# A change to a kernel

A Trainium2 kernel in raw Bass. Each change is traced through the code before it is run; then its result is given, and at the end why.

## The inputs

From the reference program:

~~~python
kernel_name = 'mk_macaron_d1_jaxref_r8_c8e553'
~~~

The reference program's inputs, by name, type and shape:

~~~text
L0_attn_x: float32 [4, 1024, 128]
L0_attn_W_disp: float32 [128, 256]
L0_attn_W_val: float32 [128, 128]
L0_attn_rel_pos_emb: float32 [64, 16]
L0_attn_W_strain: float32 [16, 16]
L0_attn_W_pos: float32 [16, 16]
L0_attn_W_bond: float32 [16, 1]
L0_attn_W_dmg: float32 [16, 16]
L0_attn_b_dmg: float32 [16]
L0_attn_W_dmg_out: float32 [16, 1]
L0_attn_b_dmg_out: float32 [1]
L0_attn_W_cproj: float32 [128, 128]
L0_ffn_rms_w: float32 [128]
L0_ffn_gate_w: float32 [8, 128]
L0_ffn_W1: float32 [8, 128, 512]
L0_ffn_b1: float32 [8, 512]
L0_ffn_W2: float32 [8, 512, 128]
L0_ffn_b2: float32 [8, 128]
~~~

## The kernel

This version passes the check below. Parts that the changes do not touch are left out, as marked.

~~~python
import concourse.bass as bass
from concourse import mybir
from contextlib import ExitStack
def prog(nc, x, W_disp, W_val, rel_pos_emb, W_strain, W_pos, W_bond, W_dmg, b_dmg, W_dmg_out,
         b_dmg_out, W_cproj, rms_w, gate_w, W1, b1, W2, b2, out):
    fp32 = mybir.dt.float32
    i32 = mybir.dt.int32
    u32 = mybir.dt.uint32
    ALU = mybir.AluOpType
    ACT = mybir.ActivationFunctionType
    AX = mybir.AxisListType
    B, T, D = x.shape
    HORIZON, BD = rel_pos_emb.shape
    H = W_disp.shape[1] // BD
    HS = D // H
    P = 128
    TILES = B * T // P
    TB = T // P
    HH = P // BD
    HALVES = H // HH
    BANK = 512
    NB = T // BANK
    OFFS = 16
    GROUPS = HORIZON // OFFS
    PAD = 16
    LTW = GROUPS * T + HORIZON
    BANDW = P + HORIZON
    LN_EPS = 1e-5
    RMS_EPS = 1e-6
    E, _, FF = W1.shape
    FC = FF // P
    SORTED = TILES + E
    UNROLL = 8
    LOOPS = SORTED // UNROLL - 1
    UNITS = 2 * B
    QUADS = 16
    SKEWS = 16
    ctx = ExitStack()
    with ctx:
        def sb(name, shape, dt=fp32):
            return ctx.enter_context(nc.sbuf_tensor(name, shape, dt))
        def pb(name, cols):
            return ctx.enter_context(nc.psum_tensor(name, [P, cols], fp32))
        def sem(name):
            return ctx.enter_context(nc.semaphore(name))
        def window(first, dims):
            return bass.AP(tensor=first.tensor, offset=first.offset, ap=[first.ap[0]] + dims)
        X = sb("X", [P, TILES, D])
        YT = sb("YT", [P, B * T])
        A = [sb(f"A{i}", [P, 4, T]) for i in range(4)]
        DQ, BQ = A[0:2], A[2:4]
        DPAD = [sb(f"DPAD{i}", [P, PAD + T]) for i in range(2)]
        SPAD = sb("SPAD", [P, PAD + T])
        LTF = [sb("LT0", [P, LTW]), sb("LT1", [P, LTW])]
        LT = [lt[:, 0:GROUPS * T].rearrange("p (g t) -> p g t", g=GROUPS) for lt in LTF]
        R = sb("R", [P, 4 * T + 4 * HH * HORIZON + 2 * 2 * HH * BANDW])
        WFF = R
        W1S = R[:, 0:E * FF].rearrange("p (e f) -> p e f", e=E)
        W2AT = E * FF
        W2S = R[:, W2AT:W2AT + E * FF].rearrange("p (e c d) -> p e c d", e=E, c=FC)
        SPAREAT = 2 * E * FF
        SPARE = R[:, SPAREAT:SPAREAT + UNROLL * (D + 1)]
        SPAREN = SPARE.rearrange("p (n d) -> p n d", d=D + 1)
        LTSF = R[:, 0:GROUPS * T]
        LTS = LTSF.rearrange("p (g s) -> p g s", g=GROUPS)
        WT = [R[:, GROUPS * T + i * HH * HORIZON:GROUPS * T + (i + 1) * HH * HORIZON].rearrange(
            "p (h j) -> p h j", h=HH) for i in range(4)]
        BWAT = GROUPS * T + 4 * HH * HORIZON
        BWF = [R[:, BWAT + i * 2 * HH * BANDW:BWAT + (i + 1) * 2 * HH * BANDW].rearrange(
            "p (i c) -> p i c", i=2) for i in range(2)]
        BW = [bw.rearrange("p i (h c) -> p i h c", h=HH) for bw in BWF]
        VGAP = 48
        VF = sb("V", [P, TB * 4 * VGAP])
        V = VF[:, :].rearrange("p (n q c) -> p n q c", n=TB, q=4)
        RD = sb("RD", [P, T])
        SPREAD = RD[:, :].rearrange("p (n j h) -> p n j h", j=OFFS, h=HH)
        M4 = sb("M4", [P, GROUPS, TB, HH])
        M8 = sb("M8", [P, TB, HH])
        UID = LTF[0][:, 0:TILES * (D + 1)].rearrange("p (n d) -> p n d", d=D + 1)
        U = UID[:, :, 0:D]
        YG = LTF[1][:, 0:TILES * D].rearrange("p (n d) -> p n d", d=D)
        B1S = YT
        B2S = RD
        AF = [A[i // 2][:, 2 * (i % 2):2 * (i % 2) + 2, :].rearrange("p i t -> p (i t)") for i in range(8)]
        NSQ = [AF[6][:, 0:T].rearrange("p (n d) -> p n d", d=D),
               AF[7][:, 0:T].rearrange("p (n d) -> p n d", d=D)]
        UT = [AF[2][:, 0:T], AF[3][:, 0:T]]
        GT = [AF[5][:, i * TILES * E:(i + 1) * TILES * E].rearrange("p (n e) -> p n e", e=E)
              for i in range(8)]
        XS = [AF[4][:, i * (D + 1):(i + 1) * (D + 1)] for i in range(UNROLL)]
        XST = [AF[6][:, i * P:(i + 1) * P] for i in range(2)]
        HB = [AF[7][:, i * FF:(i + 1) * FF] for i in range(2)]
        HS_ = [AF[0][:, i * FF:(i + 1) * FF] for i in range(2)]
        HST = [AF[1][:, i * FF:(i + 1) * FF] for i in range(2)]
        YB = [AF[6][:, (2 + i) * D:(3 + i) * D] for i in range(4)]
        STAT = AF[4][:, 1040:1040 + 6 * TILES].rearrange("p (k n) -> p k n", k=6)
        POS = AF[4][:, 1232:1264].bitcast(u32)
        SCORE = AF[4][:, 1264:1296]
        SMALL = AF[4][:, 1296:1344].rearrange("p (k e) -> p k e", k=6)
        CNTI = AF[4][:, 1344:1352].bitcast(i32)
        EIDF = AF[4][:, 1352:1392]
        EID = AF[4][:, 1392:1432].bitcast(i32)
        ONES = AF[4][:, 1536:1536 + P]
        TRI = AF[4][:, 1664:1664 + P]
        COLS = sb("COLS", [P, E + 1])
        GATEW = sb("GATEW", [P, E])
        IT = sb("IT", [P, 4], i32)
        ITF = sb("ITF", [P, 4])
        COL = sb("COL", [P, 128])
        CMASK = sb("CMASK", [P, HORIZON + 48])
        IDENT = sb("IDENT", [P, P])
        SELROW = sb("SELROW", [P, P])
        WSEL = sb("WSEL", [P, 2, 4, 32])
        BDMG = sb("BDMG", [P, 1])
        BOUTH = sb("BOUTH", [P, 1])
        PCOL = sb("PCOL", [P, HORIZON])
        G0 = sb("G0", [P, 2])
        F = sb("F", [P, HALVES, 2, P])
        WVAL = sb("WVAL", [P, D])
        WC = sb("WC", [P, HALVES, D])
        scratch = AF[0].bitcast(i32)
        COLI = scratch[:, 0:128]
        COLSI = scratch[:, 128:256]
        COLBI = scratch[:, 256:384]
        CMI = scratch[:, 384:384 + HORIZON + 48]
        COLH = AF[1][:, 0:128]
        COLB = AF[1][:, 128:256]
        WDISP = AF[7][:, T:T + HALVES * P]
        WDT = AF[7][:, T + 2 * P:T + 4 * P].rearrange("p (h c) -> p h c", h=HALVES)
        BDW = AF[7][:, T + 4 * P:T + 6 * P].rearrange("p (k c) -> p k c", k=2)
        ROWS = AF[6][0:E + 1, T:T + D]
        WREP = AF[6][:, T + 128:T + 160].rearrange("p (k c) -> p k c", k=2)
        REL = AF[6][0:HORIZON, T + 160:T + 176]
        RELT = AF[6][0:BD, T + 176:T + 240]
        WPOS = AF[6][0:BD, T + 240:T + 256]
        WPOSR = AF[6][0:BD, T + 256:T + 384].rearrange("p (h c) -> p h c", h=HH)
        WCOL = AF[6][:, T + 384:T + 386]
        BOUT = AF[6][:, T + 386:T + 387]
        CT = pb("CT", T)
        ACC = [pb("ACC0", T), pb("ACC1", T)]
        SP, SD, SB = CT, ACC[0], ACC[1]
        MX = [pb("MX0", BANK), pb("MX1", BANK)]
        xs_d = nc.dram_tensor("sorted_tokens", (SORTED * P, D + 1), fp32, kind="Internal").ap()
        ys_d = nc.dram_tensor("expert_outputs", (B * T + UNROLL * P, D), fp32, kind="Internal").ap()
        flat_d = nc.dram_tensor("exponentials", (P, LTW), fp32, kind="Internal").ap()
        band_d = nc.dram_tensor("band", (TB, P, HH * BANDW), fp32, kind="Internal").ap()
# ... lines 147 to 178 left out
        y_loaded = [sem(f"y_loaded{i}") for i in range(B)]
        x_arrived = [sem(f"x_arrived{i}") for i in range(UNROLL)]
        y_stored = [sem(f"y_stored{i}") for i in range(4)]
        x_turned = sem("x_turned")
# ... lines 183 to 194 left out
        g0_ready = sem("g0_ready")
        band_cleared = sem("band_cleared")
        bond_proj_done = sem("bond_proj_done")
        damage_proj_done = sem("damage_proj_done")
# ... lines 199 to 204 left out
        d_used = sem("d_used")
        b_used = sem("b_used")
        tanh_done = sem("tanh_done")
        logits_ready = sem("logits_ready")
        max_turned = sem("max_turned")
        max_part = sem("max_part")
        max_final = sem("max_final")
        max_done = sem("max_done")
        max_spread = sem("max_spread")
        shifted = sem("shifted")
        exp_done = sem("exp_done")
        flat_written = sem("flat_written")
        skewed = sem("skewed")
        v_done = sem("v_done")
        v_ready = sem("v_ready")
        den_done = sem("den_done")
        recip_done = sem("recip_done")
        lts_turned = sem("lts_turned")
        wt_ready = sem("wt_ready")
        band_written = [sem(f"band_written{i}") for i in range(4)]
        bw_loaded = [sem(f"bw_loaded{i}") for i in range(2)]
        num_done = sem("num_done")
        o_ready = sem("o_ready")
        cproj_done = sem("cproj_done")
        x_added = sem("x_added")
        out_stored = sem("out_stored")
        def known(u):
            return isinstance(u, int)
        def lag(m):
            return OFFS * (m // 4) + m % 4
        def negated(m):
            return m % 4 == 3
        def columns(m, half):
            return slice(max(lag(m), half * BANK), (half + 1) * BANK)
        def later(sem_name, engine, ph, i, c, back):
            if ph > 0 or not isinstance(i, int) or UNROLL * i + c - back >= 0:
                engine.wait_ge(sem_name, ph * SORTED + UNROLL * i + c - back + 1)
        def slots(engine, slot):
            for i in (0, None, LOOPS):
                held = {}
                if i is None:
                    with engine.Fori(1, LOOPS) as i:
                        for c in range(1, UNROLL + 1):
                            slot(i, c, held)
                else:
                    for c in range(1 if i else -2, UNROLL + 1):
                        slot(i, c, held)
        def inside(i, c):
            return not isinstance(i, int) or 0 <= UNROLL * i + c < SORTED
        def experts_of(engine, i, c, held):
            for t in (c + 1, c - 1):
                if inside(i, t) and t not in held:
                    held[t] = engine.value_load(EID[0:1, bass.ds(UNROLL * i + t, 1)], min_val=0, max_val=E - 1)
            return held.get(c + 1), held.get(c - 1)
        block = ctx.enter_context(nc.Block())
        WL = 16 * (1 + 5 * HH + 4 + 2 * HH)
        @block.sync
        def _(sp):
            for b in range(B):
                sp.dma_start(X[:, b * TB:(b + 1) * TB, :],
                             x[b].rearrange("(n p) d -> p n d", p=P)).then_inc(x_loaded[b], 16)
                if b == 0:
                    sp.dma_start(ROWS[0:E, :], gate_w).then_inc(rows_loaded, 16)
                    sp.dma_start(ROWS[E:E + 1, :], rms_w.unsqueeze(0)).then_inc(rows_loaded, 16)
            sp.wait_ge(spare_ready, 1)
            def clear_sorted():
                sp.dma_start(xs_d.rearrange("(g p n) d -> p g (n d)", p=P, n=UNROLL),
                             SPARE.unsqueeze(1).broadcast_to([P, SORTED // UNROLL, UNROLL * (D + 1)])
                             ).then_inc(xs_cleared, 16)
            def load_experts():
                sp.dma_start(W1S, W1.rearrange("e d f -> d e f")).then_inc(ffn_loaded, 16)
                for e in range(E):
                    sp.dma_start(W2S[:, e, :, :], W2[e].rearrange("(c f) d -> f c d", c=FC)
                                 ).then_inc(ffn_loaded, 16)
                sp.dma_start(B1S[:, :], b1.rearrange("e f -> (e f)").partition_broadcast(P)
                             ).then_inc(ffn_loaded, 16)
                sp.dma_start(B2S[:, :], b2.rearrange("e d -> (e d)").partition_broadcast(P)
                             ).then_inc(ffn_loaded, 16)
            clear_sorted()
            load_experts()
            sp.dma_start(WDISP, W_disp).then_inc(w_loaded, 16)
            for h in range(HH):
                rows = slice(h * BD, (h + 1) * BD)
                sp.dma_start(WREP[rows, 0, :], W_strain).then_inc(w_loaded, 16)
                sp.dma_start(WREP[rows, 1, :], W_dmg).then_inc(w_loaded, 16)
                sp.dma_start(WCOL[rows, 0:1], W_bond).then_inc(w_loaded, 16)
                sp.dma_start(WCOL[rows, 1:2], W_dmg_out).then_inc(w_loaded, 16)
                sp.dma_start(BDMG[rows, :], b_dmg.unsqueeze(1)).then_inc(w_loaded, 16)
            sp.dma_start(REL, rel_pos_emb).then_inc(w_loaded, 16)
            sp.dma_start(WPOS, W_pos).then_inc(w_loaded, 16)
# ... lines 295 to 297 left out
            for hh in range(HALVES):
                for h in range(HH):
                    row = 32 * (h % 4) + 16 * (h // 4)
                    first = (hh * HH + h) * HS
                    sp.dma_start(WC[row:row + HS, hh, :], W_cproj[first:first + HS, :]).then_inc(w_loaded, 16)
            def sorted_tiles(ph):
                sp.wait_ge(scattered, 16 * TILES * (ph + 1))
                for c in range(UNROLL):
                    sp.dma_start(XS[c], xs_d[c * P:(c + 1) * P, :]).then_inc(x_arrived[c], 16)
                with sp.Fori(0, LOOPS) as i:
                    for c in range(UNROLL):
                        sp.wait_ge(y_stored[c % 4], 16 * ((SORTED // 4) * ph + 2 * i + c // 4 + 1))
                        sp.dma_start(XS[c], xs_d[bass.ds((UNROLL * i + UNROLL + c) * P, P), :]
                                     ).then_inc(x_arrived[c], 16)
                for k in range(4):
                    sp.wait_ge(y_stored[k], 16 * (SORTED // 4) * (ph + 1))
                for b in range(B):
                    sp.dma_start(YG[:, b * TB:(b + 1) * TB, :],
                                 ys_d[b * T:(b + 1) * T, :].rearrange("(n p) d -> p n d", p=P)
                                 ).then_inc(y_loaded[b], 16)
            sorted_tiles(0)
            clear_sorted()
            sp.dma_start(band_d.rearrange("n s c -> s n c"),
                         VF[:, :].unsqueeze(1).broadcast_to([P, TB, HH * BANDW])).then_inc(band_cleared, 16)
            def bands(v, hh):
                sp.wait_ge(exp_done, v + 1)
                if not (known(v) and v == 0):
                    sp.wait_ge(lts_turned, TB * v)
                sp.dma_start(flat_d, LTF[hh][:, :]).then_inc(flat_written, 16)
                sp.wait_ge(flat_written, 16 * (v + 1))
                skew = bass.AP(tensor=flat_d.tensor, offset=0,
                               ap=[[HH * LTW + 1, OFFS], [LTW, HH], [T + OFFS, GROUPS], [1, T]])
                sp.dma_start(LTS, skew).then_inc(skewed, 16)
                for op in ("w0", "w1", "w2", "w3", "r0", "w4", "w5", "r1", "w6", "w7", "r2", "r3"):
                    n = int(op[1])
                    if op[0] == "w":
                        sp.wait_ge(wt_ready, TB * v + n + 1)
                        to = bass.AP(tensor=band_d.tensor, offset=n * P * HH * BANDW,
                                     ap=[[HH * BANDW + 1, P], [BANDW, HH], [1, HORIZON]])
                        sp.dma_start(to, WT[n % 4]).then_inc(band_written[n % 4], 16)
                    else:
                        for blk in (2 * n, 2 * n + 1):
                            sp.wait_ge(band_written[blk % 4], 16 * (2 * v + blk // 4 + 1))
                        if not (known(v) and v == 0 and n < 2):
                            sp.wait_ge(num_done, 4 * v + n - 1)
                        if known(v) and v == 0 and n == 0:
                            sp.wait_ge(xs_cleared, 32)
                        sp.dma_start(BWF[n % 2], band_d[2 * n:2 * n + 2].rearrange("i s c -> s i c")
                                     ).then_inc(bw_loaded[n % 2], 16)
            def store(b):
                sp.wait_ge(ffn_added, B + b + 1)
                sp.dma_start(out[b].rearrange("(n p) d -> p n d", p=P),
                             X[:, b * TB:(b + 1) * TB, :]).then_inc(out_stored, 16)
            for v in range(UNITS):
                bands(v, v % 2)
            sp.wait_ge(num_done, 4 * UNITS)
            sp.wait_ge(x_added, 2 * UNITS)
            load_experts()
            sorted_tiles(1)
            for b in range(B):
                store(b)
            sp.wait_ge(out_stored, 16 * B)
        @block.gpsimd
        def _(pool):
# ... lines 362 to 365 left out
            pool.iota(COLBI, [[1, 8], [0, 16]], base=0, channel_multiplier=0).then_inc(pool_const, 1)
            pool.iota(CMI, [[1, HORIZON + 48]], base=-48, channel_multiplier=0).then_inc(pool_const, 1)
            pool.wait_ge(spare_cleared, 1)
            pool.iota(SPAREN[:, :, D:D + 1].bitcast(i32), [[P, UNROLL]], base=B * T, channel_multiplier=1
                      ).then_inc(spare_ready, 1)
            def scatter(ph):
                pool.wait_ge(norm_ready, 2 * B * ph + 1)
                pool.iota(UID[:, :, D:D + 1].bitcast(i32), [[P, TILES]], base=0, channel_multiplier=1
                          ).then_inc(numbered, 1)
                pool.wait_ge(numbered, ph + 1)
                pool.wait_ge(route_ready, ph + 1)
                pool.wait_ge(xs_cleared, 16 * (ph + 1))
                for n in range(TILES):
                    pool.indirect_dma_start(
                        out=xs_d, out_offset=bass.IndirectOffsetOnAxis(POS[:, n:n + 1], 0),
                        in_=UID[:, n, :], in_offset=None).then_inc(scattered, 16)
            def outputs(ph):
                for t in range(SORTED):
                    pool.wait_ge(y_ready, SORTED * ph + t + 1)
                    pool.indirect_dma_start(
                        out=ys_d, out_offset=bass.IndirectOffsetOnAxis(XS[t % UNROLL][:, D:D + 1].bitcast(u32), 0),
                        in_=YB[t % 4], in_offset=None).then_inc(y_stored[t % 4], 16)
            scatter(0)
            outputs(0)
            def difference(u, hh, m):
                if m == 0:
                    pool.wait_ge(dpad_ready, 2 * u + 2)
                if not (known(u) and u == 0 and m < 2):
                    pool.wait_ge(d_used, QUADS * u + m - 1)
                lo = lag(m)
                n = 3 if m == 0 else 4
                past = window(DPAD[hh][:, PAD - 12:PAD - 11], [[4, n], [1, T - lo]])
                now = window(DPAD[hh][:, PAD + lo:PAD + lo + 1], [[0, n], [1, T - lo]])
                one, other = (now, past) if negated(m) else (past, now)
                pool.tensor_tensor(DQ[m % 2][:, 0:n, lo:T], one, other, ALU.subtract).then_inc(diff_d, 1)
            for u in (0, 1):
# ... lines 402 to 410 left out
        def _(act):
            def squares(r, b):
                act.wait_ge(norm_centred, B * r + b + 1)
                act.activation(NSQ[b % 2], U[:, b * TB:(b + 1) * TB, :], ACT.Square).then_inc(norm_squares, 1)
            def roots(r, b):
                act.wait_ge(norm_args, B * r + b + 1)
                cols = slice(b * TB, (b + 1) * TB)
                act.activation(STAT[:, 5, cols], STAT[:, 2, cols], ACT.Sqrt).then_inc(norm_roots, 1)
            def norm(r, after):
                for b in range(B + 2):
                    if b < B:
                        squares(r, b)
                    if 1 <= b <= B:
                        roots(r, b - 1)
                    if b >= 2:
                        after(b - 2)
            def evacuate(ph, b):
                act.wait_ge(u_transposed, 2 * B * ph + b + 1)
                if b >= 2:
                    act.wait_ge(gate_logits, B * ph + b - 1)
                act.activation(UT[b % 2], ACC[b % 2][:, :], ACT.Copy).then_inc(u_evacuated, 1)
# ... lines 432 to 434 left out
                def slot(i, c, held):
                    if inside(i, c + 1):
                        later(biased, act, ph, i, c + 1, 0)
                        later(h_turned, act, ph, i, c + 1, 2)
                        act.activation(HS_[(c + 1) % 2], HB[(c + 1) % 2], ACT.Silu).then_inc(silu_done, 1)
                    if inside(i, c):
                        later(h_turned, act, ph, i, c, 0)
                        later(down_done, act, ph, i, c, 2)
                        act.activation(HST[c % 2], ACC[0][:, (c % 2) * BANK:(c % 2 + 1) * BANK], ACT.Copy
                                       ).then_inc(ht_ready, 1)
# ... lines 445 to 448 left out
            def tokens(b):
                act.wait_ge(u_transposed, B + b + 1)
                act.activation(YT[:, b * T:(b + 1) * T], ACC[b % 2][:, :], ACT.Copy).then_inc(yt_ready, 1)
            norm(1, tokens)
            act.wait_ge(weights_ready, 6)
            act.activation(G0[:, 0:1], BDMG[:, :], ACT.Gelu).then_inc(g0_ready, 1)
            act.activation(G0[:, 1:2], PCOL[:, HORIZON - 1:HORIZON], ACT.Gelu).then_inc(g0_ready, 1)
            def gelu_damage(u, m):
                act.wait_ge(diff_d, QUADS * u + m + 1)
                quad = DQ[m % 2][:, 0:3 if m == 0 else 4, lag(m):T]
                act.activation(quad, quad, ACT.Gelu, bias=BDMG[:, :], scale=-1.0 if negated(m) else 1.0
                               ).then_inc(gelu_d, 1)
            def gelu_bond(u, m):
                act.wait_ge(diff_b, QUADS * u + m + 1)
                quad = BQ[m % 2][:, 0:3 if m == 0 else 4, lag(m):T]
                act.activation(quad, quad, ACT.Gelu).then_inc(gelu_b, 1)
            def damage(u, hh, jg):
                act.wait_ge(d_used, QUADS * u + 4 * jg + 4)
                if jg == 0 and not (known(u) and u < 2):
                    act.wait_ge(skewed, SKEWS * (u - 1))
                    act.wait_ge(den_done, 2 * (u - 1))
                act.activation(LT[hh][:, jg, :], SD[:, :], ACT.Tanh, bias=BOUTH[:, :], scale=0.5
                               ).then_inc(tanh_done, 1)
            def exponentials(v, hh):
                act.wait_ge(shifted, 2 * v + 2)
                act.activation(LT[hh][:, :, :], LT[hh][:, :, :], ACT.Exp).then_inc(exp_done, 1)
            def unit(u, hh, v):
                for m in range(QUADS):
                    gelu_damage(u, m)
                    gelu_bond(u, m)
                    if m % 4 == 3:
                        damage(u, hh, m // 4)
                    if m == 2 and v is not None:
                        exponentials(v, 1 - hh)
# ... lines 483 to 500 left out
        def _(dve):
            dve.memset(WC[:, :, :], 0.0).then_inc(dve_const, 1)
            dve.memset(VF[:, :], 0.0).then_inc(dve_const, 1)
            dve.memset(LTF[0][:, TILES * (D + 1):LTW], 0.0).then_inc(dve_const, 1)
            dve.memset(LTF[1][:, GROUPS * T:LTW], 0.0).then_inc(dve_const, 1)
            done = [4]
            def step(ins):
                ins.then_inc(dve_const, 1)
                done[0] += 1
                dve.wait_ge(dve_const, done[0])
# ... lines 511 to 520 left out
            def attention_constants():
# ... lines 522 to 544 left out
                for kind in range(2):
                    step(dve.tensor_tensor(BDW[:, kind, :].rearrange("p (h c) -> p h c", c=BD),
                                           COLB.rearrange("p (h c) -> p h c", c=BD),
                                           WREP[:, kind, :].unsqueeze(1).broadcast_to([P, HH, BD]), ALU.mult))
                dve.tensor_copy(WPOSR, WPOS.unsqueeze(1).broadcast_to([BD, HH, BD])).then_inc(consts_ready, 1)
                dve.wait_ge(pe_const, 2)
                dve.tensor_copy(RELT, MX[0][0:BD, 0:HORIZON]).then_inc(weights_ready, 1)
                dve.wait_ge(pe_const, 3)
                dve.tensor_copy(WDT.rearrange("p h c -> p (h c)"), MX[1][:, 0:HALVES * P]).then_inc(weights_ready, 1)
                dve.wait_ge(pe_const, 4)
                dve.tensor_copy(PCOL[:, :], MX[0][:, 0:HORIZON]).then_inc(weights_ready, 1)
                dve.wait_ge(pe_const, 5)
                dve.tensor_copy(F[:, :, :, :].rearrange("p h k c -> p (h k c)"), MX[1][:, :]).then_inc(weights_ready, 1)
            def wide(row, b):
                return STAT[:, row, b * TB:(b + 1) * TB].unsqueeze(2).broadcast_to([P, TB, D])
            def norm(r, rms, arrive):
                for b in range(B + 1):
                    if b < B:
                        arrive(b)
                        norm_centre(r, b)
                    if b > 0:
                        norm_scale(r, b - 1, rms)
            def norm_centre(r, b):
                tiles = slice(b * TB, (b + 1) * TB)
                n = B * r + b + 1
                dve.tensor_reduce(STAT[:, 0, tiles], X[:, tiles, :], AX.X, ALU.add).then_inc(norm_sums, 1)
                dve.wait_ge(norm_sums, n)
                dve.tensor_scalar(STAT[:, 1, tiles], STAT[:, 0, tiles], 1.0 / D, None, ALU.mult
                                  ).then_inc(norm_means, 1)
                dve.wait_ge(norm_means, n)
                dve.tensor_tensor(U[:, tiles, :], X[:, tiles, :], wide(1, b), ALU.subtract
                                  ).then_inc(norm_centred, 1)
# ... lines 577 to 600 left out
            def rstep(ins):
                ins.then_inc(route_steps, 1)
                routed[0] += 1
                dve.wait_ge(route_steps, routed[0])
            def spread(table):
                return table.unsqueeze(2).broadcast_to([P, TILES, E])
# ... lines 607 to 686 left out
            def add_outputs(ph, b):
                dve.wait_ge(y_loaded[b], 16 * (ph + 1))
                for n in range(b * TB, (b + 1) * TB):
                    last = dve.scalar_tensor_tensor(X[:, n, :], YG[:, n, :], SCORE[:, n:n + 1], X[:, n, :],
                                                    ALU.mult, ALU.add)
                last.then_inc(ffn_added, 1)
                dve.wait_ge(ffn_added, B * ph + b + 1)
            def copy_damage(u, hh, half):
                dve.wait_ge(damage_proj_done, 2 * u + half + 1)
                if not (known(u) and u < 2):
                    dve.wait_ge(diff_d, QUADS * (u - 1))
                at = PAD + half * BANK
                bank = MX[half] if known(u) and u == 0 else MX[1]
                dve.tensor_copy(DPAD[hh][:, at:at + BANK], bank[:, :]).then_inc(dpad_ready, 1)
            def copy_bond(u):
                dve.wait_ge(bond_proj_done, u + 1)
                dve.tensor_copy(SPAD[:, PAD:PAD + T], SP[:, :]).then_inc(spad_ready, 1)
                dve.wait_ge(spad_ready, u + 1)
            def difference(u, m):
                if not (known(u) and u == 0 and m < 2):
                    dve.wait_ge(b_used, QUADS * u + m - 1)
                lo = lag(m)
                for i in range(3 if m == 0 else 4):
                    back = 4 * (3 - i)
                    j = lo + back
                    last = dve.scalar_tensor_tensor(
                        BQ[m % 2][:, i, lo:T], SPAD[:, PAD - back:PAD - back + T - lo],
                        PCOL[:, HORIZON - 1 - j:HORIZON - j], SP[:, lo:T], ALU.add, ALU.subtract)
                last.then_inc(diff_b, 1)
            def logits(u, hh, jg):
                dve.wait_ge(tanh_done, 4 * u + jg + 1)
                dve.wait_ge(b_used, QUADS * u + 4 * jg + 4)
                dve.scalar_tensor_tensor(LT[hh][:, jg, :], LT[hh][:, jg, :], -5.0, SB[:, :], ALU.mult, ALU.add
                                         ).then_inc(logits_ready, 1)
            def maxima(u, jg, half):
                dve.wait_ge(max_turned, 8 * u + 2 * jg + half + 1)
                bank = MX[0] if jg == 2 else MX[half]
                dve.tensor_reduce(M4[:, jg, half * 4:half * 4 + 4, :],
                                  bank[:, :].rearrange("p (n j h) -> p n h j", n=4, h=HH), AX.X, ALU.max
                                  ).then_inc(max_part, 1)
            def out_rows(v, half):
                dve.wait_ge(num_done, 4 * v + 2 * half + 2)
                dve.wait_ge(recip_done, 2 * v + half + 1)
                cols = slice(half * BANK, (half + 1) * BANK)
                dve.tensor_tensor(RD[:, cols], MX[half][:, :], RD[:, cols], ALU.mult).then_inc(o_ready, 1)
            def add_x(v, vb, half):
                dve.wait_ge(cproj_done, 2 * v + half + 1)
                first = vb * TB + half * TB // 2
                xs = X[:, first:first + TB // 2, :]
                dve.tensor_tensor(xs, xs, MX[half][:, :].rearrange("p (n d) -> p n d", d=D), ALU.add
                                  ).then_inc(x_added, 1)
            def task(m, hh, v, vb, u=None, nxt=False):
                if v is not None:
                    if m == 0:
# ... lines 741 to 746 left out
                        dve.wait_ge(max_final, v + 1)
                        dve.tensor_reduce(SPREAD, M8[:, :, :].unsqueeze(2).unsqueeze(4).broadcast_to(
                            [P, TB, OFFS, HH, 1]), AX.X, ALU.max).then_inc(max_done, 1)
                    if m == 1:
                        lt = LT[1 - hh]
                        for half in range(2):
                            dve.wait_ge(max_spread, 2 * v + half + 1)
                            cols = slice(half * BANK, (half + 1) * BANK)
                            dve.tensor_tensor(lt[:, :, cols], lt[:, :, cols],
                                              window(MX[half][:, 0:1], [[0, GROUPS], [1, BANK]]), ALU.subtract
                                              ).then_inc(shifted, 1)
                    if m == 2:
                        dve.wait_ge(v_done, v + 1)
                        if known(v) and v == 0:
                            dve.wait_ge(band_cleared, 16)
                        vals = MX[0][:, :].rearrange("p (n r q e) -> p n r q e", n=TB, r=2, q=4)
                        for r in range(2):
                            last = dve.tensor_copy(V[:, :, :, 32 * r:32 * r + HS], vals[:, :, r, :, :])
                        last.then_inc(v_ready, 1)
                if m in (2, 3) and nxt:
                    copy_damage(u + 1, 1 - hh, m - 2)
                if v is not None:
                    if m in (3, 4):
                        half = m - 3
                        dve.wait_ge(den_done, 2 * v + half + 1)
                        dve.reciprocal(RD[:, half * BANK:(half + 1) * BANK], MX[half][:, :]).then_inc(recip_done, 1)
                    if 6 <= m <= 9:
                        for blk in (2 * (m - 6), 2 * (m - 6) + 1):
                            dve.wait_ge(lts_turned, TB * v + blk + 1)
                            if not (known(v) and v == 0 and blk < 4):
                                dve.wait_ge(band_written[blk % 4], 16 * (2 * v + blk // 4))
                            dve.tensor_copy(WT[blk % 4], MX[blk % 2][:, :].rearrange("p (j h) -> p h j", h=HH)
                                            ).then_inc(wt_ready, 1)
                    if m == 11:
                        out_rows(v, 0)
                    if m == 12:
                        add_x(v, vb, 0)
                if u is not None:
                    if m in (5, 10):
                        for half in range(2):
                            maxima(u, m // 10, half)
                    if m in (13, 14):
                        maxima(u, 2, m - 13)
                if v is not None:
                    if m == 14:
                        out_rows(v, 1)
                    if m == 15:
                        add_x(v, vb, 1)
            def unit(u, hh, v, vb, v2, vb2, nxt):
                copy_bond(u)
                difference(u, 0)
                if v2 is not None:
                    task(15, 1 - hh, v2, vb2)
                for m in range(1, QUADS):
                    if m % 4 == 1 and m > 1:
                        logits(u, hh, m // 4 - 1)
                    if m == 1 and v is not None:
                        logits(v, 1 - hh, 3)
                    difference(u, m)
                    task(m - 1, hh, v, vb, u, nxt)
            norm(0, True, lambda b: dve.wait_ge(x_loaded[b], 16))
            route(0)
            attention_constants()
            experts(0)
            norm(1, False, lambda b: add_outputs(0, b))
            for half in range(2):
                copy_damage(0, 0, half)
            for u in range(UNITS):
                v = u - 1 if u > 0 else None
                v2 = u - 2 if u > 1 else None
                unit(u, u % 2, v, (u - 1) // 2, v2, (u - 2) // 2, u < UNITS - 1)
            task(15, 1, UNITS - 2, B - 1)
            logits(UNITS - 1, 1, 3)
            for m in range(QUADS):
                task(m, 0, UNITS - 1, B - 1)
                if m == 1:
                    for b in range(B):
# ... lines 824 to 827 left out
                        if b > 0:
                            norm_scale(2, b - 1, True)
            dve.wait_ge(x_added, 2 * UNITS)
            norm_centre(2, B - 1)
            norm_scale(2, B - 1, True)
            route(1)
            experts(1)
            for b in range(B):
                add_outputs(1, b)
        @block.tensor
        def _(pe):
            pe.wait_ge(consts_ffn, 1)
# ... lines 840 to 842 left out
            def attention_constants():
                pe.wait_ge(consts_ready, 1)
                pe.wait_ge(w_loaded, WL)
                pe.transpose(MX[0][0:BD, 0:HORIZON], REL[:, :], IDENT[0:HORIZON, 0:HORIZON]).then_inc(pe_const, 1)
                for hh in range(HALVES):
                    last = pe.transpose(MX[1][:, hh * P:(hh + 1) * P], WDISP[:, hh * P:(hh + 1) * P], IDENT[:, :])
                last.then_inc(pe_const, 1)
                pe.wait_ge(weights_ready, 4)
                pe.matmul(MX[0][:, 0:HORIZON], WPOSR[:, :, :].rearrange("p h c -> p (h c)"), RELT[:, :],
                          start=True, stop=True).then_inc(pe_const, 1)
                for hh in range(HALVES):
                    for kind in range(2):
# ... lines 855 to 859 left out
            def turn(r, b):
                pe.wait_ge(norm_ready, B * r + b + 1)
                for n in range(TB):
                    last = pe.transpose(ACC[b % 2][:, n * P:(n + 1) * P], U[:, b * TB + n, :], IDENT[:, :])
                last.then_inc(u_transposed, 1)
            def gate(ph, b):
                if b >= 2:
                    pe.wait_ge(u_evacuated, B * ph + b - 1)
                turn(2 * ph, b)
                pe.wait_ge(u_evacuated, B * ph + b + 1)
                for n in range(TB):
                    at = (b * TB + n) * E
                    last = pe.matmul(CT[:, at:at + E], UT[b % 2][:, n * P:(n + 1) * P], GATEW[:, :],
                                     start=True, stop=True)
                last.then_inc(gate_logits, 1)
            def ffn(ph):
# ... lines 876 to 884 left out
                def slot(i, c, held):
                    e_up, e_down = experts_of(pe, i, c, held)
                    if inside(i, c + 2):
                        k = (c + 2) % 2
                        pe.wait_ge(x_arrived[(c + 2) % UNROLL],
                                   16 * ((SORTED // UNROLL) * ph + i + (c + 2) // UNROLL + 1))
                        later(xt_ready, pe, ph, i, c + 2, 2)
                        pe.transpose(MX[k][:, 0:P], XS[(c + 2) % UNROLL][:, 0:D], IDENT[:, :]).then_inc(x_turned, 1)
                    if inside(i, c + 1):
                        k = (c + 1) % 2
                        later(xt_ready, pe, ph, i, c + 1, 0)
                        later(biased, pe, ph, i, c + 1, 2)
                        pe.matmul(CT[:, k * BANK:(k + 1) * BANK], XST[k], WFF[:, bass.ds(e_up * FF, FF)],
                                  start=True, stop=True).then_inc(up_done, 1)
                    if inside(i, c):
                        k = c % 2
# ... lines 901 to 924 left out
            def damage_half(u, b, hh, half):
                bank = MX[half] if known(u) and u == 0 else MX[1]
                pe.matmul(bank[:, :], F[:, hh, 0, :], YT[:, b * T + half * BANK:b * T + (half + 1) * BANK],
                          start=True, stop=True).then_inc(damage_proj_done, 1)
            def bond(u, b, hh):
                if not (known(u) and u == 0):
                    pe.wait_ge(diff_b, QUADS * u)
                for half in range(NB):
                    last = pe.matmul(SP[:, half * BANK:(half + 1) * BANK], F[:, hh, 1, :],
                                     YT[:, b * T + half * BANK:b * T + (half + 1) * BANK], start=True, stop=True)
                last.then_inc(bond_proj_done, 1)
            def reduce(m, kind, quad, sums):
                k = m % 4
                for half in range(NB):
                    cols = columns(m, half)
                    for q in range(4):
                        if m == 0 and q == 0:
                            src = G0[:, 1 - kind:2 - kind].broadcast_to([P, BANK])
                        else:
                            src = quad[:, 3 - q, cols]
                        last = pe.matmul(sums[32 * q:32 * q + 32, cols], WSEL[:, kind, k, :], src,
                                         start=(k == 0), stop=(k == 3), tile_position=(0, 32 * q),
                                         skip_group_check=True)
                return last
            def reduce_damage(u, m):
                if m % 4 == 0 and not (known(u) and u == 0 and m == 0):
                    pe.wait_ge(tanh_done, 4 * u + m // 4)
                pe.wait_ge(gelu_d, QUADS * u + m + 1)
                reduce(m, 1, DQ[m % 2], SD).then_inc(d_used, 1)
            def reduce_bond(u, m):
                if m % 4 == 0 and not (known(u) and u == 0 and m == 0):
                    pe.wait_ge(logits_ready, 4 * u + m // 4)
                pe.wait_ge(gelu_b, QUADS * u + m + 1)
                if m % 4 == 3:
                    at = 48 - OFFS * (m // 4)
                    pe.matmul(SB[:, 0:HORIZON], IDENT[:, :], CMASK[:, at:at + HORIZON],
                              start=False, stop=False, skip_group_check=True)
                reduce(m, 0, BQ[m % 2], SB).then_inc(b_used, 1)
            def turn_logits(u, hh, jg, half):
                if half == 0:
                    pe.wait_ge(logits_ready, 4 * u + jg + 1)
                bank = MX[0] if jg == 2 else MX[half]
                for i in range(4):
                    tok = (4 * half + i) * P
                    last = pe.transpose(bank[:, i * P:(i + 1) * P], LT[hh][:, jg, tok:tok + P], IDENT[:, :])
                last.then_inc(max_turned, 1)
            def spread_max(v):
                pe.wait_ge(max_done, v + 1)
                for half in range(2):
                    for i in range(4):
                        last = pe.matmul(MX[half][:, i * P:(i + 1) * P],
                                         SPREAD[:, 4 * half + i, :, :].rearrange("p j h -> p (j h)"),
                                         IDENT[:, :], start=True, stop=True)
                    last.then_inc(max_spread, 1)
            def values(v, vb, hh):
                for blk in range(TB):
                    last = pe.matmul(MX[0][:, blk * 64:blk * 64 + 64], YT[:, vb * T + blk * P:vb * T + (blk + 1) * P],
                                     WVAL[:, hh * 64:hh * 64 + 64], start=True, stop=True)
                last.then_inc(v_done, 1)
            def denominators(v, hh, half):
                for g in range(GROUPS):
                    last = pe.matmul(MX[half][:, :], SELROW[:, :], LT[hh][:, g, half * BANK:(half + 1) * BANK],
                                     start=(g == 0), stop=(g == GROUPS - 1))
                last.then_inc(den_done, 1)
            def turn_skewed(v, blk):
                for g in range(GROUPS):
                    last = pe.transpose(MX[blk % 2][:, g * P:(g + 1) * P], LTS[:, g, blk * P:(blk + 1) * P],
                                        IDENT[:, :])
                last.then_inc(lts_turned, 1)
            def numerators(v, c):
                pe.wait_ge(bw_loaded[c % 2], 16 * (2 * v + c // 2 + 1))
                for i in range(2):
                    blk = 2 * c + i
                    half, at = blk // 4, (blk % 4) * P
                    width = BANDW if blk % 4 < 3 else P
                    for r in range(2):
                        for q in range(4):
                            rows = slice(32 * q, 32 * q + 32)
                            gap = V[:, blk, q, 16 * r:16 * r + 32]
                            last = pe.matmul(MX[half][rows, at:at + width], gap, BW[c % 2][:, i, 4 * r + q, 0:width],
                                             start=(blk == 0 and r == 0), stop=(blk % 4 == 3 and r == 1),
                                             tile_position=(0, 32 * q), skip_group_check=True)
                    if blk == 3:
                        for r in range(2):
                            for q in range(4):
                                rows = slice(32 * q, 32 * q + 32)
                                gap = V[:, blk, q, 16 * r:16 * r + 32]
                                last = pe.matmul(MX[1][rows, 0:HORIZON], gap,
                                                 BW[c % 2][:, i, 4 * r + q, P:BANDW],
                                                 start=(r == 0), stop=False,
                                                 tile_position=(0, 32 * q), skip_group_check=True)
                last.then_inc(num_done, 1)
            def cproj(v, hh, half):
                pe.wait_ge(o_ready, 2 * v + half + 1)
                for i in range(4):
                    tok = (4 * half + i) * P
                    last = pe.matmul(MX[half][:, i * P:(i + 1) * P], RD[:, tok:tok + P], WC[:, hh, :],
                                     start=True, stop=True)
                last.then_inc(cproj_done, 1)
            def piece(m, hh, v, vb, u=None, nxt=None):
                some = v is not None
                lead = u is not None
                if m == 0 and some:
                    if not (known(v) and v == 0):
                        pe.wait_ge(x_added, 2 * v)
                    pe.wait_ge(max_part, 8 * v + 6)
                    for half in range(2):
                        turn_logits(v, 1 - hh, 3, half)
                if m == 1 and some:
                    spread_max(v)
                if m == 2:
                    if some:
# ... lines 1037 to 1052 left out
                if m == 5 and lead:
                    if some:
                        pe.wait_ge(recip_done, 2 * v + 2)
                    else:
                        pe.wait_ge(dpad_ready, 2 * u + 4)
                    for half in range(2):
                        turn_logits(u, hh, 0, half)
                if 6 <= m <= 9 and some:
                    if m == 6:
                        pe.wait_ge(skewed, SKEWS * (v + 1))
                    for blk in (2 * (m - 6), 2 * (m - 6) + 1):
                        if blk >= 2:
                            pe.wait_ge(wt_ready, TB * v + blk - 1)
                        elif lead:
                            pe.wait_ge(max_part, 8 * u + blk + 1)
                        else:
                            pe.wait_ge(recip_done, 2 * v + blk + 1)
                        turn_skewed(v, blk)
                if m == 10 and lead:
                    if some:
                        pe.wait_ge(wt_ready, TB * v + TB)
                    else:
                        pe.wait_ge(max_part, 8 * u + 2)
                    for half in range(2):
                        turn_logits(u, hh, 1, half)
                if m == 11 and some:
                    if lead:
                        pe.wait_ge(max_part, 8 * u + 4)
                    else:
                        pe.wait_ge(wt_ready, TB * v + TB)
                    numerators(v, 0)
# ... lines 1084 to 1103 left out
            def unit(u, hh, v, vb, nxt):
                for m in range(QUADS):
                    if m == QUADS - 1 and nxt is not None:
                        bond(u + 1, nxt, 1 - hh)
                    reduce_damage(u, m)
                    piece(m, hh, v, vb, u, nxt)
                    reduce_bond(u, m)
# ... lines 1111 to 1117 left out
            GATES = {4: 0, 6: 1, 8: 2}
# ... lines 1119 to 1124 left out
_INS = ['L0_attn_x', 'L0_attn_W_disp', 'L0_attn_W_val', 'L0_attn_rel_pos_emb', 'L0_attn_W_strain', 'L0_attn_W_pos', 'L0_attn_W_bond', 'L0_attn_W_dmg', 'L0_attn_b_dmg', 'L0_attn_W_dmg_out', 'L0_attn_b_dmg_out', 'L0_attn_W_cproj', 'L0_ffn_rms_w', 'L0_ffn_gate_w', 'L0_ffn_W1', 'L0_ffn_b1', 'L0_ffn_W2', 'L0_ffn_b2']
_OUTS = [((4, 1024, 128), 'float32')]
def kernel(**inputs):
# ... lines 1128 to 1133 left out
    for name in _INS:
        a = _np.ascontiguousarray(inputs[name])
        arrays[f"in_{name}_dram"] = a
        args.append(nc.dram_tensor(f"in_{name}_dram", a.shape, _mybir.dt.from_np(a.dtype), kind="ExternalInput").ap())
    for i, (shape, dtype) in enumerate(_OUTS):
        dt = _mybir.dt.from_np(_np.dtype(dtype))
        args.append(nc.dram_tensor(f"out_{i}_dram", shape, dt, kind="ExternalOutput").ap())
# ... lines 1141 to 1145 left out
~~~

## The check

Each version is built for the chip and then run in the instruction-level simulator with its race detector on. The run must end, and the outputs must be finite and agree with the reference within bounds. A version can fail by a data race, a semaphore race, a deadlock, NaN or inf, wrong values, a read of memory that it has not written, or a refusal by the build. The simulator fills memory that was never written with NaN and refuses most reads of bytes that still belong to an earlier tile. The race detector takes semaphore waits and drains, with what follows from them, as order. Queue order serves between TensorE's matmuls and transposes, except in the row-tile case below; on another engine it does not order a compute instruction's write after an earlier compute instruction's read, whatever the distance. It also counts as data races, when nothing orders them, two engines on one PSUM bank and 32-partition quadrant, reads included; two matmuls from different row tiles of one tiling mode into one bank and quadrant; and two Pool instructions in which different Q7 cores both read or both write the same 16 partitions, the cores being counted from each operand's start partition. A wait on an engine's compute instruction covers its earlier compute instructions. Most reads of SBUF or PSUM bytes last written under another tensor's name are refused, padding included.

## Change 1, to the kernel above

~~~diff
--- before.py
+++ after.py
@@ -24,7 +24,8 @@
     GROUPS = HORIZON // OFFS
     PAD = 16
     LTW = GROUPS * T + HORIZON
-    BANDW = P + HORIZON
+    KEYS = 64
+    BANDW = KEYS + HORIZON
     LN_EPS = 1e-5
     RMS_EPS = 1e-6
     E, _, FF = W1.shape
@@ -54,6 +55,7 @@
         LTF = [sb("LT0", [P, LTW]), sb("LT1", [P, LTW])]
         LT = [lt[:, 0:GROUPS * T].rearrange("p (g t) -> p g t", g=GROUPS) for lt in LTF]
         R = sb("R", [P, 4 * T + 4 * HH * HORIZON + 2 * 2 * HH * BANDW])
+        assert R.shape[1] >= 2 * E * FF + UNROLL * (D + 1)
         WFF = R
         W1S = R[:, 0:E * FF].rearrange("p (e f) -> p e f", e=E)
         W2AT = E * FF
@@ -71,6 +73,7 @@
         BW = [bw.rearrange("p i (h c) -> p i h c", h=HH) for bw in BWF]
         VGAP = 48
         VF = sb("V", [P, TB * 4 * VGAP])
+        assert VF.shape[1] >= HH * BANDW
         V = VF[:, :].rearrange("p (n q c) -> p n q c", n=TB, q=4)
         RD = sb("RD", [P, T])
         SPREAD = RD[:, :].rearrange("p (n j h) -> p n j h", j=OFFS, h=HH)
@@ -318,7 +321,8 @@
             sorted_tiles(0)
             clear_sorted()
             sp.dma_start(band_d.rearrange("n s c -> s n c"),
-                         VF[:, :].unsqueeze(1).broadcast_to([P, TB, HH * BANDW])).then_inc(band_cleared, 16)
+                         VF[:, 0:HH * BANDW].unsqueeze(1).broadcast_to([P, TB, HH * BANDW])
+                         ).then_inc(band_cleared, 16)
             def bands(v, hh):
                 sp.wait_ge(exp_done, v + 1)
                 if not (known(v) and v == 0):
@@ -332,12 +336,14 @@
                     n = int(op[1])
                     if op[0] == "w":
                         sp.wait_ge(wt_ready, TB * v + n + 1)
-                        to = bass.AP(tensor=band_d.tensor, offset=n * P * HH * BANDW,
-                                     ap=[[HH * BANDW + 1, P], [BANDW, HH], [1, HORIZON]])
-                        sp.dma_start(to, WT[n % 4]).then_inc(band_written[n % 4], 16)
+                        for z in range(P // KEYS):
+                            to = bass.AP(tensor=band_d.tensor, offset=(n * P + z * KEYS) * HH * BANDW,
+                                         ap=[[HH * BANDW + 1, KEYS], [BANDW, HH], [1, HORIZON]])
+                            sp.dma_start(to, WT[n % 4][z * KEYS:(z + 1) * KEYS, :, :]
+                                         ).then_inc(band_written[n % 4], 16)
                     else:
                         for blk in (2 * n, 2 * n + 1):
-                            sp.wait_ge(band_written[blk % 4], 16 * (2 * v + blk // 4 + 1))
+                            sp.wait_ge(band_written[blk % 4], 32 * (2 * v + blk // 4 + 1))
                         if not (known(v) and v == 0 and n < 2):
                             sp.wait_ge(num_done, 4 * v + n - 1)
                         if known(v) and v == 0 and n == 0:
@@ -774,7 +780,7 @@
                         for blk in (2 * (m - 6), 2 * (m - 6) + 1):
                             dve.wait_ge(lts_turned, TB * v + blk + 1)
                             if not (known(v) and v == 0 and blk < 4):
-                                dve.wait_ge(band_written[blk % 4], 16 * (2 * v + blk // 4))
+                                dve.wait_ge(band_written[blk % 4], 32 * (2 * v + blk // 4))
                             dve.tensor_copy(WT[blk % 4], MX[blk % 2][:, :].rearrange("p (j h) -> p h j", h=HH)
                                             ).then_inc(wt_ready, 1)
                     if m == 11:
@@ -993,26 +999,26 @@
                 last.then_inc(lts_turned, 1)
             def numerators(v, c):
                 pe.wait_ge(bw_loaded[c % 2], 16 * (2 * v + c // 2 + 1))
+                def strip(i, z, r, q, bank, at, first, width, start):
+                    blk = 2 * c + i
+                    keys = slice(z * KEYS, (z + 1) * KEYS)
+                    return pe.matmul(MX[bank][32 * q:32 * q + 32, at:at + width],
+                                     V[keys, blk, q, 16 * r:16 * r + 32],
+                                     BW[c % 2][keys, i, 4 * r + q, first:first + width],
+                                     start=start, stop=False, tile_position=(z * KEYS, 32 * q),
+                                     skip_group_check=True)
                 for i in range(2):
                     blk = 2 * c + i
                     half, at = blk // 4, (blk % 4) * P
-                    width = BANDW if blk % 4 < 3 else P
                     for r in range(2):
-                        for q in range(4):
-                            rows = slice(32 * q, 32 * q + 32)
-                            gap = V[:, blk, q, 16 * r:16 * r + 32]
-                            last = pe.matmul(MX[half][rows, at:at + width], gap, BW[c % 2][:, i, 4 * r + q, 0:width],
-                                             start=(blk == 0 and r == 0), stop=(blk % 4 == 3 and r == 1),
-                                             tile_position=(0, 32 * q), skip_group_check=True)
+                        for z in range(P // KEYS):
+                            width = BANDW if blk % 4 < 3 or z == 0 else KEYS
+                            for q in range(4):
+                                last = strip(i, z, r, q, half, at + z * KEYS, 0, width, blk == 0 and r == 0 and z == 0)
                     if blk == 3:
                         for r in range(2):
                             for q in range(4):
-                                rows = slice(32 * q, 32 * q + 32)
-                                gap = V[:, blk, q, 16 * r:16 * r + 32]
-                                last = pe.matmul(MX[1][rows, 0:HORIZON], gap,
-                                                 BW[c % 2][:, i, 4 * r + q, P:BANDW],
-                                                 start=(r == 0), stop=False,
-                                                 tile_position=(0, 32 * q), skip_group_check=True)
+                                last = strip(i, 1, r, q, 1, 0, KEYS, HORIZON, r == 0)
                 last.then_inc(num_done, 1)
             def cproj(v, hh, half):
                 pe.wait_ge(o_ready, 2 * v + half + 1)
~~~

### Trace

1. The hunks in order.
 - Constants: `KEYS = 64` is added and `BANDW` becomes `KEYS + HORIZON`. This touches R's size, the `BWF`/`BW` views, `band_d` and the band clear.
 - After R: an assert on its columns.
 - After `VF`: an assert on its columns.
 - sync, band clear: the source becomes `VF[:, 0:HH * BANDW]`.
 - sync, `bands`: each block is written to `band_d` by two DMAs of 64 partitions, both on `band_written[n % 4]`. The reader waits for multiples of 32.
 - vector, `task`: the wait before rewriting `WT` uses 32.
 - tensor, `numerators`: each 128-row matmul becomes two 64-row matmuls at `tile_position=(z * KEYS, 32 * q)`, with new columns, widths and start flags. The spill from block 3 into MX[1] uses z = 1 only. Banks MX[0] and MX[1], all four quadrants.

2. Sizes. D = 128 and T = 1024 from the output shape. `RELT` spans `T + 176:T + 240`, so HORIZON = 64 and GROUPS = 4. `REL` and `WPOS` are 16 columns wide, so BD = 16 and HH = 8. `EID` holds 40 = 32 + E entries, so E = 8. `B1S` is YT with 4096 columns, so E*FF = 4096 and FF = 512. BANDW falls from 192 to 128. R = 4096 + 2048 + 2*2*8*128 = 10240 columns. The first assert needs 8192 + 8*129 = 9224, so it holds. VF has 8*4*48 = 1536 columns against 8*128 = 1024, so the second holds too. SBUF use shrinks.

3. Do the moved `BWF` views meet SPARE or the expert weights at a new time? `BWAT` = 6144, so BWF[0] is 6144..8192 and BWF[1] is 8192..10240. SPARE is 8192..9224, now wholly in BWF[1]. The second `clear_sorted` reads SPARE. `if known(v) and v == 0 and n == 0: sp.wait_ge(xs_cleared, 32)` stands on the sync queue ahead of the first load into BWF[0], and so ahead of every load into BWF[1]. The last `load_experts()` comes after `sp.wait_ge(num_done, 4 * UNITS)`. Ordered.

4. Does the clear cover `band_d`? The tensor is (8, 128, 1024). The source broadcasts 1024 columns of VF over 8 blocks, so all is written. VF is zeroed by `dve.memset(VF[:, :], 0.0)`, and `v_ready` work on V waits for `band_cleared` when v = 0. Covered.

5. Band writes. For z = 0, partition p writes at p*1025 + h*128 + j, that is row p, head h, column p + j, with maximum 63 + 63 = 126 < 128. No head spills into its neighbour. For z = 1 the offset is (n*128 + 64)*1024 and the source is `WT[n % 4][64:128]`, with column p - 64 + j. Both sides have shape [64, 8, 64]. The two writes touch disjoint rows. Later units write the same diagonals, so the cleared zeros stay.

6. Semaphore counts. Each `band_written[k]` gets 32 per block, and blocks k and k + 4 use it in a unit. For v = 0: block 0 brings 32, and the reader of n = 0 waits 32*(0+0+1) = 32. Block 4 is issued only after `wt_ready` 5, whose copy waited for `band_written[0] >= 32*(0+1)`... here the code gives 32*(2*0 + 4//4) = 32, the full count of block 0. So increments of block 4 cannot fill in for block 0. For r2, blocks 4 and 5 need 64. For v = 1, block 0: the copy waits 32*2 = 64, and the write then brings 96, matching the reader's 32*(2+0+1) = 96. Two DMAs share one semaphore within a block, but only the complete total is waited for, which is what the Trainium skill's DMA page asks for: only the full count says the data landed. No semaphore race here.

7. Columns of `numerators`. Key row s = 64z + s' contributes at column at + 64z + c, with c = s' + j. Block 0, z = 0: columns 0..128; z = 1: 64..192. Block 2, z = 1: 320..448. Block 3, z = 0: 384..512; z = 1 has width 64, 448..512, and the band columns 64..128 go to MX[1] columns 0..64. Block 7 z = 1 drops its spill past T, as before. The mathematics matches the 192-wide band, and no output crosses a bank.

8. Start flags. MX[0]: start is set at blk 0, r 0, z 0, once per quadrant q, clearing that quadrant's bits. Every later write lacks it and adds or overwrites. MX[1]: `r == 0` of the block 3 spill sets it per quadrant, then r = 1 adds, and block 4 has start False. Values come out right if the writes are serial. `stop` is never True, but `skip_group_check=True` is passed, and the Trainium skill's PSUM page gives `last_mm` no effect on the chip.

9. Operand legality. Stationary is V[keys] of 64 rows and 32 columns, moving is BW[keys] of 64 rows, and both start at partition 0 or 64. The output starts at 32q. Tile position (64z, 32q) agrees with both start partitions. Partitions 64..127 of V and BW are written by the vector copy and the load. Nothing for the build to refuse is visible.

10. Are the two halves ordered in PSUM? The old matmuls used `tile_position=(0, 32 * q)` with all 128 rows, so a single row tile. Now, for i = 0, r = 0, the queue holds z = 0, q = 0..3 at (0, 0), (0, 32), (0, 64), (0, 96), and then z = 1, q = 0..3 at (64, 0), (64, 32), (64, 64), (64, 96). Both groups write MX[0]: (0, 0) writes partitions 0..31, columns 0..128, and (64, 0) writes partitions 0..31, columns 64..192. That is one bank and one quadrant, from row tile 0 and row tile 64, both in the 64-row by 32-column mode. Overlapping columns 64..128 are even the same bytes.

11. Does any wait stand between them? `numerators` has one wait, `pe.wait_ge(bw_loaded[c % 2], ...)`, at its top, and one increment, `last.then_inc(num_done, 1)`, at its end. `strip` returns the matmul with neither. Only three matmuls into other column tiles lie between (0, 0) and (64, 0), and they are no order. The Trainium skill's PSUM page says two TensorE writes from different row tiles of one mode into one bank and quadrant collide, with software responsible for keeping them apart. The check counts exactly this pair as a data race, and TensorE queue order does not serve across row tiles. The pair recurs at r = 1, at every block, and, unless a left-out wait orders them, between the z = 1 spill into MX[1] and block 4's z = 0.

12. Could something earlier in the run stop it? The projections, first FFN and gelu chain are untouched. The parts of `piece`, `slot` and `ffn` left out do not lie between the two strips of one call. The first `numerators(0, 0)` is reached in unit 1 at m = 11 with its inputs loaded.

13. Weighing. Band addresses, columns, flags, counts and overlays hold. The unordered pair of row tiles in MX[0] is certain on every schedule, at the first call of `numerators`. If it were serialized the values would agree, so no other failure competes. The forecast is a data race on the PSUM bank.

Verdict before the run: it fails with a data race (chance of passing: 4 in 100).

### Result

The version failed with a data race.

~~~text
PsumBankConflict: PSUM bank conflict (core 0): PE WRITE(MX0) and the earlier PE WRITE(MX0) both use PSUM bank 6, partitions 0-31, and nothing orders them: the earlier instruction is PE instruction #1068 and engine PE is only synchronized with PE instructions through #1051. PSUM collision: two Tensor Engine matmuls from different row tiles (stationary operands at SBUF partitions 0 and 64, tiling mode 64x32) write the same PSUM bank quadrant (partitions 0-31 and 0-31) without ordering. The PE array runs different row tiles of one tiling mode concurrently; on trn2 this is NRT error 1004 (PSUM_COLLISION) at 4 or more fp32 columns per matmul and silently wrong sums at 1-2 columns.
Prior Instruction I-8218 :  PE Matmult wait:S[bw_loaded0]>=16 out=[dt.float32@MX0_set:[[512, 32], [1, 128]]] in=[dt.float32@R_set+6144:[[10240, 64], [1, 128]], dt.float32@V_set:[[1536, 64], [1, 32]]] start_tensor_calc=True stop_tensor_calc=False tile_size=(64, 32) tile_position=(0, 0) 
Current Instruction I-8222 :  PE Matmult out=[dt.float32@MX0_set+64:[[512, 32], [1, 128]]] in=[dt.float32@R_set+661504:[[10240, 64], [1, 128]], dt.float32@V_set+98304:[[1536, 64], [1, 32]]] start_tensor_calc=False stop_tensor_calc=False tile_size=(64, 32) tile_position=(64, 0) 
~~~

## Trying a fix

Steps 10 and 11 found this fault: PE I-8218 at tile_position (0, 0) and I-8222 at (64, 0) both write MX0, bank 6, partitions 0-31. I-8218 is #1068, while PE is synchronized only through #1051. Here a completion wait or an explicit drain must stand between matmuls of the two row tiles that write one bank and quadrant, also between calls.

~~~diff
--- before.py
+++ after.py
@@ -228,4 +228,5 @@
         bw_loaded = [sem(f"bw_loaded{i}") for i in range(2)]
         num_done = sem("num_done")
+        upper_keys_done = sem("upper_keys_done")
         o_ready = sem("o_ready")
         cproj_done = sem("cproj_done")
@@ -1008,16 +1009,22 @@
                                      start=start, stop=False, tile_position=(z * KEYS, 32 * q),
                                      skip_group_check=True)
-                for i in range(2):
-                    blk = 2 * c + i
-                    half, at = blk // 4, (blk % 4) * P
-                    for r in range(2):
-                        for z in range(P // KEYS):
-                            width = BANDW if blk % 4 < 3 or z == 0 else KEYS
+                if c > 0:
+                    pe.wait_ge(num_done, 4 * v + c)
+                for z in range(P // KEYS):
+                    if z == 1:
+                        pe.wait_ge(upper_keys_done, 4 * v + c + 1)
+                    for i in range(2):
+                        blk = 2 * c + i
+                        half, at = blk // 4, (blk % 4) * P
+                        width = BANDW if blk % 4 < 3 or z == 0 else KEYS
+                        for r in range(2):
                             for q in range(4):
                                 last = strip(i, z, r, q, half, at + z * KEYS, 0, width, blk == 0 and r == 0 and z == 0)
-                    if blk == 3:
-                        for r in range(2):
-                            for q in range(4):
-                                last = strip(i, 1, r, q, 1, 0, KEYS, HORIZON, r == 0)
+                        if blk == 3 and z == 1:
+                            for r in range(2):
+                                for q in range(4):
+                                    last = strip(i, 1, r, q, 1, 0, KEYS, HORIZON, r == 0)
+                    if z == 0:
+                        last.then_inc(upper_keys_done, 1)
                 last.then_inc(num_done, 1)
             def cproj(v, hh, half):
~~~

Each call runs all row-tile-0 strips, waits for their completion, then runs row tile 64. The next call waits for num_done, which also orders the MX1 spill before block 4. For c = 0, the x_added chain covers the preceding unit. Starts still precede accumulation in each quadrant, and both counts are already issued on PE. One added semaphore and the calls in left-out lines are the remaining risks, both small. Chance of passing: 88 in 100.

The patched version passed the check.

The run confirms that the waits remove the reported conflict and bring no other failure; the patched version was not run on a chip. The patch cures the fault with real order and keeps the 64-key bands. It gives up overlap between row tiles 0 and 64. The `num_done` wait for c > 0 was not tested alone; whether left-out waits already separate some calls is not shown. No other printed place needs mending.

## Why change 1 failed

The deciding rule, stated by the check and by the message, is that matmuls from different row tiles of one tiling mode may not write one PSUM bank and quadrant without synchronization. Before the change, every strip contracted all 128 rows in a single row tile, so TensorE queue order was enough. A chip is harmed too: the message gives error 1004 at four or more fp32 columns per matmul, and each strip writes 64 or 128.

The trace in hindsight. Steps 10 and 11 decided it. No printed line contradicts them.

One claim of step 11 rests on left-out lines of `piece`: that the pair recurs between the z = 1 spill into MX[1] and block 4's z = 0. Those writes lie in calls c = 1 and c = 2. The load waited for by c = 2 follows only `num_done` 4v + 1, which covers c = 0, but an unseen wait might order them. The patched version waits there for `4 * v + c`, which covers c = 1 as well.

Step 13's agreement of values is supported: the patched version keeps the band addresses, columns and DMA counts, and it passed.

To carry over. When a matmul with a full-height contraction is split into strips at different SBUF start partitions, check that a wait on completion or a drain separates every two row tiles of one tiling mode that write one PSUM bank and quadrant, between calls as well as inside the loop. Queue order and matmuls into other column tiles do not separate them.
